# A change to a kernel

A Trainium2 kernel in raw Bass for eight cores. Each change is traced through the code before it is run; then its result is given, and at the end why.

## The inputs

From the reference program:

~~~python
kernel_name = 'mk_seq_preln_d1_jaxref_2048_523892'
def setup_inputs(seed: int = 0):
    np.random.seed(seed)
    _w = jnp.asarray
    def _L0_attn_setup():
        import jax, jax.numpy as jnp
        import numpy as np
        DIM = 2048
        N_HEAD = 16
        HEAD_DIM = DIM // N_HEAD
        key = jax.random.key(seed)
        k1, k2, k3 = jax.random.split(key, 3)
        B, N = (8, 4096)
        x = jax.random.normal(k1, (B, N, DIM), dtype=jnp.float32)
        w_qkv = jax.random.normal(k2, (3 * DIM, DIM), dtype=jnp.float32) * DIM ** (-0.5)
        w_proj = jax.random.normal(k3, (DIM, DIM), dtype=jnp.float32) * DIM ** (-0.5)
        return {'x': x, 'w_qkv': w_qkv, 'w_proj': w_proj}
    _L0_attn_in = _L0_attn_setup()
    def _L0_ffn_setup():
        import jax, jax.numpy as jnp
        import numpy as np
        LHS_BITS = 8
        RHS_BITS = 8
        def fake_quant(x, bits, axes):
            qmax = 2.0 ** (bits - 1) - 1.0
            amax = jnp.max(jnp.abs(x), axis=axes, keepdims=True)
            scale = jnp.where(amax > 0, amax / qmax, jnp.ones_like(amax))
            q = jnp.clip(jnp.round(x / scale), -qmax, qmax) * scale
            return x + jax.lax.stop_gradient(q - x)
        key = jax.random.key(seed)
        k1, k2, k3 = jax.random.split(key, 3)
        B, S, D, F = (4, 2048, 2048, 2048)
        x = jax.random.normal(k1, (B, S, D), dtype=jnp.float32)
        kernel = jax.random.normal(k2, (D, F), dtype=jnp.float32) * (1.0 / np.sqrt(D))
        bias = jax.random.normal(k3, (F,), dtype=jnp.float32) * 0.02
        return {'x': x, 'kernel': kernel, 'bias': bias}
    _L0_ffn_in = _L0_ffn_setup()
    _d = {
        "L0_attn_x": _L0_attn_in["x"],
        "L0_attn_w_qkv": _L0_attn_in["w_qkv"],
        "L0_attn_w_proj": _L0_attn_in["w_proj"],
        "L0_ffn_kernel": _L0_ffn_in["kernel"],
        "L0_ffn_bias": _L0_ffn_in["bias"],
    }
    _x0 = _d["L0_attn_x"]
    _d["L0_attn_x"] = jax.random.normal(jax.random.fold_in(jax.random.key(seed), 1), (1, 8192, 2048), dtype=_x0.dtype)
    del _x0
    return _d
~~~

## The kernel

This version passes the check below.

~~~python
import numpy as np
import ml_dtypes
import concourse.bass as bass
import concourse.mybir as mybir
from concourse.bass_utils import run_bass_kernel_spmd
BF = ml_dtypes.bfloat16
F32 = mybir.dt.float32
BF16 = mybir.dt.bfloat16
I16 = mybir.dt.int16
AF = mybir.ActivationFunctionType
ALU = mybir.AluOpType
AX = mybir.AxisListType
NL, D, H, HD, E = 1024, 2048, 16, 128, 6144
NT, NC, NE, NG = 8, 16, 48, 32
SCALE = float(HD) ** -0.5
EPS = 1e-5
GUARD = 1e-30
Q = 1.0 / 127.0
MAGIC = 12582912.0
NW = 6
HEADE = 4
TAILE = NW
PREP0, PREPN = 8, 4
JOBS = ([(e, 0) for e in range(HEADE)] + [(e, 1) for e in range(HEADE)]
        + [(e, h) for e in range(HEADE, NE - TAILE) for h in range(2)]
        + [(e, 0) for e in range(NE - TAILE, NE)]
        + [(e, 1) for e in range(NE - TAILE, NE)])
NJ = len(JOBS)
JIDX = {jb: j for j, jb in enumerate(JOBS)}
NQ = NJ - TAILE
P0 = TAILE
Y0 = P0 + 32
NS = Y0 + 32
YORD = ([(k, u) for u in range(4) for k in range(2)]
        + [(k, u) for k in range(2, NT) for u in range(4)])
YIDX = {ku: y for y, ku in enumerate(YORD)}
L0, LP = P0 + 5, 6
LASTF = ((0, 2), (2, 3), (3, 4))
LASTC = ((1536, 1792), (1792, 2048), (0, 512), (512, 1024), (1024, 1536))
WP_WITH = {20: (0, 0), 23: (0, 1), 26: (1, 0), 29: (1, 1), 41: (0, 2), 42: (0, 3),
           43: (1, 2), 44: (1, 3), 45: (2, 0), 46: (2, 1), 47: (2, 2)}
SLOTB = (0, 1, 5)
def _qbank(j):
    if j >= NQ:
        return SLOTB[(j - NQ) % 3]
    return j % 5 if j < NQ - 10 else j % 3
QBANK = [_qbank(j) for j in range(NJ)]
QPREV = [max([i for i in range(j) if QBANK[i] == QBANK[j]], default=None)
         for j in range(NJ)]
def build_program():
    nc = bass.Bass("TRN2", target_bir_lowering=False)
    d_xatt = nc.dram_tensor("x_att", [NL, D], F32, kind="ExternalInput").ap()
    d_xres = nc.dram_tensor("x_res", [NL, D], F32, kind="ExternalInput").ap()
    d_wqkv = nc.dram_tensor("wqkv", [128 * NE, D], F32, kind="ExternalInput").ap()
    d_wp = nc.dram_tensor("wp", [512, 8192], F32, kind="ExternalInput").ap()
    d_wk = nc.dram_tensor("wk", [D, D], F32, kind="ExternalInput").ap()
    d_bias = nc.dram_tensor("bias", [1, D], F32, kind="ExternalInput").ap()
    d_ident = nc.dram_tensor("ident", [128, 128], BF16, kind="ExternalInput").ap()
    d_neg = nc.dram_tensor("neg", [128, 128], BF16, kind="ExternalInput").ap()
    d_out = nc.dram_tensor("out", [NL, D], F32, kind="ExternalOutput").ap()
    d_kq = nc.dram_tensor("kq_spill", [512, 8192], BF16).ap()
    d_bq = nc.dram_tensor("bq_spill", [1, D], F32).ap()
    BASE = 16640
    def A(name, shape, dt, offset):
        return nc.alloc_sbuf_tensor_at(name, shape, dt, offset=BASE + offset)
    aT = A("aT", [128, 16384], BF16, offset=0)
    qT = A("qT", [128, 16384], BF16, offset=32768)
    kT = A("kT", [128, 16384], BF16, offset=65536)
    vT = A("vT", [128, 16384], BF16, offset=98304)
    wpq = [A(f"wpq{u}", [128, 8192], BF16,
             offset=131072 + 16384 * u) for u in range(4)]
    wqb = [A(f"wqb{i}", [128, 2048], BF16, offset=180224 + 4096 * i)
           for i in range(NW)]
    Ebuf = [A(f"Ebuf{i}", [128, 512], BF16, offset=204800 + 1024 * i)
            for i in range(2)]
    aTT = [A(f"aTT{i}", [128, 512], BF16, offset=206848 + 1024 * i)
           for i in range(2)]
    ident = A("ident", [128, 128], BF16, offset=210944)
    neg = A("neg", [128, 128], BF16, offset=211200)
    cols = A("cols", [128, 312], F32, offset=211456)
    xbuf = [A(f"xbuf{t}", [128, 2048], F32,
              offset=(131072 + 8192 * t) if t < 6 else (65536 + 8192 * (t - 6)))
            for t in range(NT)]
    abuf = [A(f"abuf{i}", [128, 2048], BF16, offset=81920 + 4096 * i)
            for i in range(4)]
    wkf = [A(f"wkf{i}", [128, 2048], F32, offset=163840 + 8192 * i)
           for i in range(2)]
    kqr = [A(f"kqr{i}", [128, 2048], BF16, offset=155648 + 4096 * i)
           for i in range(2)]
    wkz = A("wkz", [128, 2048], F32, offset=139264)
    bia = A("bia", [128, 2048], F32, offset=65536)
    kM = A("kM", [128, 128], F32, offset=204800)
    kMT = A("kMT", [128, 128], F32, offset=205312)
    kE = A("kE", [128, 256], F32, offset=205824)
    kRow = [A(f"kRow{i}", [128, 256], F32, offset=206848 + 2048 * i)
            for i in range(2)]
    kSm = A("kSm", [128, 32], F32, offset=207872)
    sT = qT
    xqT = A("xqT", [128, 16384], BF16, offset=32768)
    yI = A("yI", [128, 16384], I16, offset=32768)
    xr = A("xr", [128, 16384], F32, offset=65536)
    kq = [A(f"kq{u}", [128, 8192], BF16,
            offset=16384 if u == 0 else 131072 + 16384 * (u - 1))
          for u in range(4)]
    V8 = [A(f"V8{i}", [128, 2048], BF16, offset=4096 * i) for i in range(2)]
    zb = A("zb", [128, 2048], F32, offset=8192)
    qx = A("qx", [128, 2048], BF16, offset=196608)
    bqb = A("bqb", [128, 2048], F32, offset=0)
    tt = [A(f"tt{i}", [128, 2048], F32,
            offset=180224 + 8192 * i if i < 2 else 200704) for i in range(3)]
    def cc(i, n=1):
        return cols[:, i:i + n]
    C_BN = [0, 24]
    C_BN2 = [48, 72]
    C_MV = [96 + 2 * t for t in range(8)]
    C_RS = [112 + t for t in range(8)]
    C_NB = [120 + t for t in range(8)]
    C_KA, C_KS, C_KR = 128, 129, 130
    C_NM = [164, 168]
    C_DEN = [180, 184]
    C_RD = [188, 192]
    C_MV2 = [196 + 2 * t for t in range(8)]
    C_NMU = [212 + t for t in range(8)]
    C_RS2 = [220 + t for t in range(8)]
    C_AM = [228 + t for t in range(8)]
    C_SC = [287 + t for t in range(8)]
    C_RR = [244 + t for t in range(8)]
    C_SX = [252 + t for t in range(8)]
    C_YM = [260, 262]
    C_SY = [268 + t for t in range(8)]
    C_RY = [276 + t for t in range(8)]
    C_EPS = 284
    C_NHALF = 285
    pF = [nc.alloc_psum_tensor(f"pF{i}", [128, 512], F32) for i in range(6)]
    pH = [nc.alloc_psum_tensor(f"pH{i}", [128, 1024], BF16) for i in range(2)]
    sems, cnt = {}, {}
    def S_(name):
        if name not in sems:
            sems[name] = nc.semaphore(name).__enter__()
            cnt[name] = 0
        return sems[name]
    def inc(instr, name, k=1):
        h = S_(name)
        instr.then_inc(h, k)
        cnt[name] += k
        return (name, cnt[name])
    def wt(eng, handle):
        eng.wait_ge(S_(handle[0]), handle[1])
    def xr_half(b, h):
        c0 = 8192 * h + 1024 * b
        return xr[:, c0:c0 + 1024]
    def xr_quarter(b, u):
        c0 = 8192 * (u // 2) + 1024 * b + 512 * (u % 2)
        return xr[:, c0:c0 + 512]
    def xr_cols(b, c0, c1):
        o = 8192 * (c0 // 1024) + 1024 * b + c0 % 1024
        return xr[:, o:o + c1 - c0]
    def xr_tile(b):
        return xr.rearrange("p (h b c) -> p b h c", h=2, b=8)[:, b, :, :]
    def y_int(k):
        return yI[:, 2048 * k:2048 * (k + 1)]
    def halves(tile):
        return tile.rearrange("p (h c) -> p h c", h=2)
    def qkv_dst(e, h):
        T = (qT, kT, vT)[e // 16]
        return T.rearrange("p (x i t) -> p i x t", x=512, i=16, t=2)[
            :, e % 16, 256 * h:256 * h + 256, :]
    def qkv_src(j):
        return pF[QBANK[j]][:, :].rearrange("p (x t) -> p x t", x=256, t=2)
    def at_dst(t, hb):
        n0 = 128 * (t % 4)
        return aT.rearrange("p (h c n) -> p h c n", h=2, c=NC)[
            :, t // 4, 8 * hb:8 * hb + 8, n0:n0 + 128]
    def wait_job_evac(eng, j):
        if j % 2 == 0:
            eng.wait_ge(S_("qEvV"), j // 2 + 1)
        else:
            eng.wait_ge(S_("qEvS"), j // 2 + 1)
    with nc.Block() as blk:
        @blk.sync
        def _(sync):
            for t in range(NT):
                inc(sync.dma_start(xbuf[t][:, :],
                                   d_xatt[128 * t:128 * (t + 1), :]),
                    f"xL{t}", 16)
                if t == 0:
                    inc(sync.dma_start(ident[:, :], d_ident[:, :]), "cL", 16)
            inc(sync.dma_start(neg[:, :], d_neg[:, :]), "cN", 16)
            sync.wait_ge(S_("qMM"), 4)
            inc(sync.dma_start(wkf[0][:, :], d_wk[0:128, :]), "kL0", 16)
            inc(sync.dma_start(wkf[1][:, :], d_wk[128:256, :]), "kL1", 16)
            sync.wait_ge(S_("qMM"), 5)
            inc(sync.dma_start(bia[:, :], d_bias.partition_broadcast(128)),
                "bL", 16)
            sync.wait_ge(S_("bQ"), 1)
            inc(sync.dma_start(d_bq[:, :], bia[0:1, :]), "bSt", 16)
            for ft in range(NC):
                sync.wait_ge(S_("kZ"), ft + 1)
                if ft + 2 < NC:
                    inc(sync.dma_start(
                        wkf[ft % 2][:, :],
                        d_wk[128 * (ft + 2):128 * (ft + 3), :]),
                        f"kL{ft % 2}", 16)
                u, f4 = ft // 4, ft % 4
                sync.wait_ge(S_("kQ"), ft + 1)
                inc(sync.dma_start(
                    d_kq[128 * u:128 * (u + 1), 2048 * f4:2048 * (f4 + 1)],
                    kqr[ft % 2][:, :]), f"kSp{ft % 2}", 16)
            def v_transpose(b):
                if b == 0:
                    sync.wait_ge(S_("qEvV"), NQ // 2)
                    sync.wait_ge(S_("qEvS"), NQ // 2)
                elif b == 4:
                    sync.wait_ge(S_("qEvV"), NJ // 2)
                    sync.wait_ge(S_("qEvS"), NJ // 2)
                if b >= 2:
                    sync.wait_ge(S_("tO"), 4 * b - 4)
                inc(sync.dma_start_transpose(
                    V8[b % 2].rearrange("p (c n) -> p c n", c=NC),
                    vT[:, 2048 * b:2048 * (b + 1)]), f"vT{b}", 16)
            def l_transpose(b):
                sync.wait_ge(S_("lQ"), 2 * b + 2)
                inc(sync.dma_start_transpose(
                    xqT[:, 2048 * b:2048 * (b + 1)].rearrange(
                        "p (c n) -> p c n", c=NC), qx[:, :]), f"lT{b}", 16)
            def kq_load(u):
                if u == 0:
                    sync.wait_ge(S_("kSp0"), 128)
                    sync.wait_ge(S_("kSp1"), 128)
                    sync.wait_ge(S_("qMM"), NJ)
                else:
                    sync.wait_ge(S_("pMM"), 28 + u)
                inc(sync.dma_start(kq[u][:, :], d_kq[128 * u:128 * (u + 1), :]),
                    f"kqL{u}", 16)
            def out_store(k):
                sync.wait_ge(S_("yR"), k + 1)
                if k == NT - 2:
                    sync.wait_ge(S_("yRg"), 1)
                inc(sync.dma_start(
                    d_out[128 * k:128 * (k + 1), :].rearrange(
                        "p (h c) -> p h c", h=2), xr_tile(k)), "oS", 16)
            for b in range(5):
                v_transpose(b)
            kq_load(0)
            l_transpose(0)
            v_transpose(5)
            v_transpose(6)
            l_transpose(1)
            v_transpose(7)
            l_transpose(2)
            sync.wait_ge(S_("tO"), NG)
            sync.wait_ge(S_("bSt"), 16)
            inc(sync.dma_start(bqb[:, :], d_bq.partition_broadcast(128)),
                "bqL", 16)
            kq_load(1)
            l_transpose(3)
            kq_load(2)
            kq_load(3)
            l_transpose(4)
            out_store(0)
            l_transpose(5)
            out_store(1)
            l_transpose(6)
            out_store(2)
            out_store(3)
            l_transpose(7)
            for k in range(4, NT - 1):
                out_store(k)
            k = NT - 1
            for i, (c0, c1) in enumerate(LASTC):
                sync.wait_ge(S_("yRq"), i + 1)
                inc(sync.dma_start(
                    d_out[128 * k:128 * (k + 1), c0:c1],
                    xr_cols(k, c0, c1)), "oS", 16)
            sync.wait_ge(S_("oS"), 16 * (NT + 4))
        @blk.gpsimd
        def _(g):
            def wq_load(e):
                inc(g.dma_start(wqb[e % NW][:, :],
                                d_wqkv[128 * e:128 * (e + 1), :]),
                    f"wL{e % NW}", 16)
            def wp_load(u, i):
                inc(g.dma_start(wpq[u][:, 2048 * i:2048 * (i + 1)],
                                d_wp[128 * u:128 * (u + 1),
                                     2048 * i:2048 * (i + 1)]),
                    f"wpL{u}", 16)
            def rstd(t):
                g.wait_ge(S_("aVar"), t + 1)
                h = inc(g.tensor_tensor(cc(C_RS[t]), cc(C_MV[t] + 1), cc(C_NHALF),
                                        ALU.pow), "aRs")
                if t < 4:
                    wt(g, h)
                    g.wait_ge(S_("aMu"), t + 1)
                    inc(g.tensor_tensor(cc(C_NB[t]), cc(C_NB[t]), cc(C_RS[t]),
                                        ALU.mult), "aRs")
            g.wait_ge(S_("vNh"), 1)
            rstd(0)
            for e in range(NE):
                if e < 5:
                    g.wait_ge(S_(f"xL{e + 1}"), 16)
                if e >= NW:
                    g.wait_ge(S_("qMM"), JIDX[(e - NW, 1)] + 1)
                wq_load(e)
                if e < 5:
                    rstd(e + 1)
                if e == 5:
                    rstd(6)
                    rstd(7)
                if e == 41:
                    g.wait_ge(S_("kSp0"), 128)
                    g.wait_ge(S_("kSp1"), 128)
                if e in WP_WITH:
                    wp_load(*WP_WITH[e])
            def norm(n):
                g.wait_ge(S_("vRc"), n + 1)
                e3 = Ebuf[n % 2].rearrange("p (j n) -> p j n", j=4)
                rb = cc(C_RD[n % 2], 4).unsqueeze(2).broadcast_to([128, 4, 128])
                inc(g.tensor_tensor(e3, e3, rb, ALU.mult), "gNm")
            wp_load(2, 3)
            for n in range(NG):
                norm(n)
                if n < 4:
                    g.wait_ge(S_("qMM"), JIDX[(NE - TAILE + n, 1)] + 1)
                    wp_load(3, n)
            k = NT - 2
            g.wait_ge(S_("yZ"), k + 1)
            h1 = xr_half(k, 1)
            h = inc(g.tensor_scalar(tt[k % 3][:, 1024:2048], y_int(k)[:, 1024:2048],
                                    cc(C_SY[k]), None, ALU.mult), "gS")
            wt(g, h)
            inc(g.tensor_tensor(h1, h1, tt[k % 3][:, 1024:2048], ALU.add), "yRg")
        @blk.scalar
        def _(s):
            def norm(t):
                s.wait_ge(S_("aRs"), 2 * t + 2)
                inc(s.activation(abuf[t % 4][:, :], xbuf[t][:, :], AF.Identity,
                                 bias=cc(C_NB[t]), scale=cc(C_RS[t])), "aN")
            def at_evac(t):
                s.wait_ge(S_("aT"), 2 * t + 2)
                src = pH[1][:, :].rearrange("p (c n) -> p c n", c=8)
                inc(s.copy(at_dst(t, 1), src), "aEvS")
            def q_evac(j):
                e, h = JOBS[j]
                s.wait_ge(S_("qMM"), j + 1)
                if e == 16:
                    s.wait_ge(S_("bSt"), 16)
                if e < 16:
                    inc(s.activation(qkv_dst(e, h), qkv_src(j), AF.Copy,
                                     scale=SCALE), "qEvS")
                else:
                    inc(s.copy(qkv_dst(e, h), qkv_src(j)), "qEvS")
            def k_round(ft):
                s.wait_ge(S_("kSc"), ft + 1)
                if ft >= 1:
                    s.wait_ge(S_("kQ"), ft)
                inc(s.activation(wkz.rearrange("p (c n) -> p c n", c=NC),
                                 wkf[ft % 2].rearrange("p (n c) -> p c n", c=NC),
                                 AF.Copy, bias=MAGIC), "kZ")
            def exps(g):
                s.wait_ge(S_("vMx"), g + 1)
                if g >= 2:
                    s.wait_ge(S_("vTr"), g - 1)
                for j in range(4):
                    cs = slice(128 * j, 128 * (j + 1))
                    i = s.activation(Ebuf[g % 2][:, cs], pF[3 + g % 2][:, cs],
                                     AF.Exp, bias=cc(C_NM[g % 2] + j),
                                     accum_out=cc(C_DEN[g % 2] + j))
                inc(i, "sEx")
            def mask(g):
                if g == 0:
                    s.wait_ge(S_("cN"), 16)
                    s.wait_ge(S_("qEvV"), (NQ - 10) // 2)
                if g >= 2:
                    s.wait_ge(S_("sEx"), g - 1)
                inc(s.copy(pF[3 + g % 2].rearrange("p (j n) -> p j n", j=4),
                           neg[:, :].unsqueeze(1).broadcast_to([128, 4, 128])), "sMk")
            def xres_load(b):
                s.wait_ge(S_("tS"), 4 * b + 4)
                s.wait_ge(S_(f"vT{b}"), 16)
                inc(s.dma_start(
                    xr_tile(b), d_xres[128 * b:128 * (b + 1), :].rearrange(
                        "p (h c) -> p h c", h=2)), f"xrL{b}", 16)
            def st_evac(g):
                s.wait_ge(S_("tO"), g + 1)
                inc(s.copy(sT[:, 512 * g:512 * (g + 1)], pF[2][:, :]), "sSt")
            def l_center(b, h):
                cs = slice(1024 * h, 1024 * (h + 1))
                if h == 0:
                    s.wait_ge(S_("lMu"), b + 1)
                    if b >= 1:
                        s.wait_ge(S_("lQ"), 2 * b)
                inc(s.activation(zb[:, cs], xr_half(b, h), AF.Identity,
                                 bias=cc(C_NMU[b])), "lC")
            def l_rstd(b):
                h = inc(s.activation(cc(C_RS2[b]), cc(C_MV2[b] + 1), AF.Ln,
                                     bias=cc(C_EPS)), "sS")
                wt(s, h)
                inc(s.activation(cc(C_RS2[b]), cc(C_RS2[b]), AF.Exp,
                                 scale=-0.5), "lRs")
            def l_round(b, h):
                cs = slice(1024 * h, 1024 * (h + 1))
                if h == 0:
                    s.wait_ge(S_("lR"), b + 1)
                inc(s.activation(zb[:, cs], zb[:, cs], AF.Copy,
                                 bias=MAGIC, scale=cc(C_RR[b])), "lZ")
            def y_round(k):
                s.wait_ge(S_("yS"), k + 1)
                inc(s.activation(y_int(k), tt[k % 3][:, :], AF.Relu,
                                 scale=cc(C_RY[k])), "yZ")
            s.wait_ge(S_("aVar0"), 1)
            inc(s.activation(cc(C_EPS + 2), cc(C_EPS), AF.Ln), "sS")
            norm(0)
            norm(1)
            at_evac(0)
            norm(2)
            at_evac(1)
            norm(3)
            at_evac(3)
            at_evac(4)
            q_evac(1)
            at_evac(5)
            at_evac(6)
            q_evac(3)
            at_evac(7)
            for j in range(4, NQ):
                if j % 2 == 1:
                    q_evac(j)
                ft, ph = (j - PREP0) // PREPN, (j - PREP0) % PREPN
                if ph == 3 and 0 <= ft < NC:
                    k_round(ft)
                if j in (NQ - 5, NQ - 3):
                    mask((j - NQ + 5) // 2)
            for sl in range(NS + 2):
                if 1 <= sl <= TAILE and (NQ + sl - 1) % 2 == 1:
                    q_evac(NQ + sl - 1)
                b, r = (sl - L0) // LP, (sl - L0) % LP
                if 0 <= b < NT:
                    if r < 2:
                        l_center(b, r)
                    if 3 <= r < 5:
                        l_round(b, r - 3)
                if sl < NG:
                    exps(sl)
                if 2 <= sl < NG + 2:
                    st_evac(sl - 2)
                if sl < NG and sl % 4 == 3:
                    xres_load(sl // 4)
                if sl + 2 < NG:
                    mask(sl + 2)
                if 0 <= b < NT and r == 0:
                    l_rstd(b)
                r = sl - Y0 - 5
                if r in (3, 4):
                    y_round(r - 3)
                if r >= 8 and r % 4 == 0 and r // 4 < NT - 1:
                    y_round(r // 4)
            k = NT - 1
            s.wait_ge(S_("yS"), NT)
            for c0, c1 in LASTC[1:]:
                cs = slice(c0, c1)
                inc(s.activation(y_int(k)[:, cs], tt[k % 3][:, cs], AF.Relu,
                                 scale=cc(C_RY[k])), "yQ")
        @blk.vector
        def _(v):
            def stats(t):
                v.wait_ge(S_(f"xL{t}"), 16)
                c0 = C_BN[t % 2]
                for q4 in range(4):
                    h = inc(v.bn_stats(cc(c0 + 6 * q4, 6),
                                       xbuf[t][:, 512 * q4:512 * (q4 + 1)]),
                            "vS")
                wt(v, h)
                h = inc(v.bn_aggr(cc(C_MV[t], 2), cc(c0, 24)), "vS")
                wt(v, h)
                inc(v.tensor_scalar(cc(C_MV[t] + 1), cc(C_MV[t] + 1), EPS, None,
                                    ALU.add), "aVar")
                if t < 4:
                    inc(v.tensor_scalar(cc(C_NB[t]), cc(C_MV[t]), -1.0, None,
                                        ALU.mult), "aMu")
            def norm(t):
                v.wait_ge(S_("aRs"), t + 5)
                v.wait_ge(S_("aT"), 2 * (t - 3))
                inc(v.tensor_scalar(abuf[t % 4][:, :], xbuf[t][:, :], cc(C_MV[t]),
                                    cc(C_RS[t]), ALU.subtract, ALU.mult), "aN")
            def at_evac(t, both=False):
                v.wait_ge(S_("aT"), 2 * t + 1)
                src = pH[0][:, :].rearrange("p (c n) -> p c n", c=8)
                inc(v.tensor_copy(at_dst(t, 0), src), "aEvV")
                if both:
                    v.wait_ge(S_("aT"), 2 * t + 2)
                    src = pH[1][:, :].rearrange("p (c n) -> p c n", c=8)
                    inc(v.tensor_copy(at_dst(t, 1), src), "aEvS")
            def q_evac(j):
                e, h = JOBS[j]
                v.wait_ge(S_("qMM"), j + 1)
                if e == 16:
                    v.wait_ge(S_("bSt"), 16)
                if e < 16:
                    inc(v.tensor_scalar(qkv_dst(e, h), qkv_src(j), SCALE, None,
                                        ALU.mult), "qEvV")
                else:
                    inc(v.tensor_copy(qkv_dst(e, h), qkv_src(j)), "qEvV")
            def scale_of(amax, sc, rc, name):
                h = inc(v.tensor_scalar(sc, amax, Q, GUARD, ALU.mult, ALU.max),
                        "vS")
                wt(v, h)
                return inc(v.reciprocal(rc, sc), name)
            def bias_quant():
                v.wait_ge(S_("bL"), 16)
                h = inc(v.reduce_max(cc(C_KA), bia[:, :], AX.X,
                                     apply_absolute_value=True), "vS")
                wt(v, h)
                h = scale_of(cc(C_KA), cc(C_KS), cc(C_KR), "vS")
                wt(v, h)
                h = inc(v.tensor_scalar(bia[:, :], bia[:, :],
                                        cc(C_KR), MAGIC, ALU.mult, ALU.add),
                        "vS")
                wt(v, h)
                inc(v.tensor_scalar(bia[:, :], bia[:, :], MAGIC,
                                    cc(C_KS), ALU.subtract, ALU.mult), "bQ")
            def k_scale(ft):
                v.wait_ge(S_(f"kL{ft % 2}"), 16 * (ft // 2 + 1))
                w3 = wkf[ft % 2].rearrange("p (n c) -> p n c", c=NC)
                h = inc(v.reduce_max(kM[:, :], w3, AX.X,
                                     apply_absolute_value=True), "vS")
                wt(v, h)
                h = inc(v.transpose(kMT[:, :], kM[:, :]), "vS")
                wt(v, h)
                h = inc(v.tensor_reduce(
                    kSm[:, 0:4], kMT.rearrange("p (j n) -> p j n", j=4), AX.X,
                    ALU.max), "vS")
                wt(v, h)
                for q in range(1, 4):
                    h = inc(v.tensor_copy(kSm[0:32, 4 * q:4 * q + 4],
                                          kSm[32 * q:32 * q + 32, 0:4]), "vS")
                wt(v, h)
                h = inc(v.tensor_reduce(
                    kSm[0:32, 16:20],
                    kSm[0:32, 0:16].rearrange("p (q j) -> p j q", q=4), AX.X,
                    ALU.max), "vS")
                wt(v, h)
                h = inc(v.tensor_scalar(kSm[0:32, 20:24], kSm[0:32, 16:20], Q,
                                        GUARD, ALU.mult, ALU.max), "vS")
                wt(v, h)
                h = inc(v.reciprocal(kSm[0:32, 24:28], kSm[0:32, 20:24]), "vS")
                wt(v, h)
                for q in range(1, 4):
                    h = inc(v.tensor_copy(kSm[32 * q:32 * q + 32, 20:28],
                                          kSm[0:32, 20:28]), "vS")
                wt(v, h)
                h = inc(v.tensor_copy(
                    kE.rearrange("p (j n) -> p j n", j=8),
                    kSm[:, 20:28].unsqueeze(2).broadcast_to([128, 8, 32])),
                    "vS")
                wt(v, h)
                return inc(v.transpose(kRow[ft % 2][:, :], kE[:, :]), "vS")
            def k_mult(ft, h):
                wt(v, h)
                w3 = wkf[ft % 2].rearrange("p (n c) -> p n c", c=NC)
                rb = kRow[ft % 2][:, 128:256].unsqueeze(2).broadcast_to([128, 128, NC])
                inc(v.tensor_tensor(w3, w3, rb, ALU.mult), "kSc")
            def k_quant(ft):
                v.wait_ge(S_("kZ"), ft + 1)
                if ft >= 2:
                    v.wait_ge(S_(f"kSp{ft % 2}"), 16 * (ft // 2))
                inc(v.scalar_tensor_tensor(
                    kqr[ft % 2].rearrange("p (c n) -> p c n", c=NC),
                    wkz.rearrange("p (c n) -> p c n", c=NC), MAGIC,
                    kRow[ft % 2][:, 0:128].unsqueeze(1).broadcast_to([128, NC, 128]),
                    ALU.subtract, ALU.mult), "kQ")
            def row_max(g):
                v.wait_ge(S_("tS"), g + 1)
                inc(v.tensor_reduce(
                    cc(C_NM[g % 2], 4),
                    pF[3 + g % 2].rearrange("p (j n) -> p j n", j=4), AX.X,
                    ALU.max, negate=True), "vMx")
            def a_recip(g):
                v.wait_ge(S_("sEx"), g + 1)
                if g >= 2:
                    v.wait_ge(S_("gNm"), g - 1)
                inc(v.reciprocal(cc(C_RD[g % 2], 4), cc(C_DEN[g % 2], 4)),
                    "vRc")
            def a_transp(g):
                v.wait_ge(S_("gNm"), g + 1)
                if g >= 2:
                    v.wait_ge(S_("tO"), g - 1)
                inc(v.transpose(aTT[g % 2][:, :], Ebuf[g % 2][:, :]), "vTr")
            def p_evac(b, u):
                v.wait_ge(S_("pMM"), 4 * b + u + 1)
                if u == 0:
                    v.wait_ge(S_(f"xrL{b}"), 16)
                xq4 = xr_quarter(b, u)
                h = inc(v.tensor_tensor(xq4, pF[SLOTB[(P0 + 4 * b + u) % 3]][:, :], xq4,
                                        ALU.add), "pEv")
                wt(v, h)
                return inc(v.bn_stats(cc(C_BN2[b % 2] + 6 * u, 6), xq4), "vS")
            def l_mean(b, h):
                wt(v, h)
                h = inc(v.bn_aggr(cc(C_MV2[b], 2), cc(C_BN2[b % 2], 24)), "vS")
                wt(v, h)
                inc(v.tensor_scalar(cc(C_NMU[b]), cc(C_MV2[b]), -1.0, None,
                                    ALU.mult), "lMu")
            def l_max(b, h):
                cs = slice(1024 * h, 1024 * (h + 1))
                v.wait_ge(S_("lC"), 2 * b + h + 1)
                return inc(v.reduce_max(cc(C_AM[b] + 8 * h), zb[:, cs], AX.X,
                                        apply_absolute_value=True), "vS")
            def l_scale(b, h0, h1):
                wt(v, h0)
                wt(v, h1)
                h = inc(v.tensor_tensor(cc(C_AM[b]), cc(C_AM[b]),
                                        cc(C_AM[b] + 8), ALU.max), "vS")
                wt(v, h)
                scale_of(cc(C_AM[b]), cc(C_SC[b]), cc(C_RR[b]), "lR")
                v.wait_ge(S_("lRs"), b + 1)
                inc(v.tensor_tensor(cc(C_SX[b]), cc(C_SC[b]), cc(C_RS2[b]),
                                    ALU.mult), "lSx")
            def l_quant(b, h):
                cs = slice(1024 * h, 1024 * (h + 1))
                v.wait_ge(S_("lZ"), 2 * b + h + 1)
                if b >= 1 and h == 0:
                    v.wait_ge(S_(f"lT{b - 1}"), 16)
                inc(v.tensor_scalar(qx[:, cs], zb[:, cs], MAGIC, None,
                                    ALU.subtract), "lQ")
            def y_evac(k, u):
                y = YIDX[(k, u)]
                v.wait_ge(S_("yMM"), y + 1)
                if u == 0:
                    v.wait_ge(S_("lSx"), k + 1)
                if k == 0 and u == 0:
                    v.wait_ge(S_("bqL"), 16)
                cs = slice(512 * u, 512 * (u + 1))
                return inc(v.scalar_tensor_tensor(
                    tt[k % 3][:, cs], pF[y % 4][:, :], cc(C_SX[k]),
                    bqb[:, cs], ALU.mult, ALU.add), "yEv")
            def y_scale(k, h):
                wt(v, h)
                h = inc(v.reduce_max(cc(C_YM[k % 2]), tt[k % 3][:, :], AX.X),
                        "vS")
                wt(v, h)
                scale_of(cc(C_YM[k % 2]), cc(C_SY[k]), cc(C_RY[k]), "yS")
            def y_add_half(k):
                v.wait_ge(S_("yZ"), k + 1)
                h0 = xr_half(k, 0)
                inc(v.scalar_tensor_tensor(h0, y_int(k)[:, 0:1024], cc(C_SY[k]), h0,
                                           ALU.mult, ALU.add), "yR")
            def y_add(k):
                v.wait_ge(S_("yZ"), k + 1)
                inc(v.scalar_tensor_tensor(xr_tile(k), halves(y_int(k)),
                                           cc(C_SY[k]), xr_tile(k), ALU.mult,
                                           ALU.add), "yR")
            inc(v.memset(cc(C_EPS), EPS), "aVar0")
            inc(v.memset(cc(C_NHALF), -0.5), "vNh")
            inc(v.memset(aTT[0][:, :], 0.0), "vZ")
            stats(0)
            stats(1)
            at_evac(0)
            stats(2)
            at_evac(1)
            stats(3)
            at_evac(2, both=True)
            stats(4)
            at_evac(3)
            norm(4)
            q_evac(0)
            stats(5)
            at_evac(4)
            norm(5)
            at_evac(5)
            stats(6)
            norm(6)
            q_evac(2)
            stats(7)
            at_evac(6)
            norm(7)
            at_evac(7)
            for j in range(4, NQ):
                if j % 2 == 0:
                    q_evac(j)
                ft, ph = (j - PREP0) // PREPN, (j - PREP0) % PREPN
                if ph == 0 and 0 <= ft < NC:
                    h_ks = k_scale(ft)
                if ph == 1 and 1 <= ft <= NC:
                    k_quant(ft - 1)
                if ph == 2 and 0 <= ft < NC:
                    k_mult(ft, h_ks)
                if j == PREP0 + 1:
                    bias_quant()
            for sl in range(NS + 1):
                if sl < NG:
                    row_max(sl)
                if 1 <= sl <= NG:
                    a_transp(sl - 1)
                f = sl - 1
                if 0 <= f < TAILE and (NQ + f) % 2 == 0:
                    q_evac(NQ + f)
                if P0 <= f < Y0:
                    b, u = (f - P0) // 4, (f - P0) % 4
                    h_bn = p_evac(b, u)
                    if u == 3:
                        l_mean(b, h_bn)
                if Y0 <= f < NS - 1:
                    k, u = YORD[f - Y0]
                    h_ev = y_evac(k, u)
                    if u == 3 and k < NT - 1:
                        y_scale(k, h_ev)
                    if k == NT - 1 and u >= 1:
                        if u == 1:
                            wt(v, h_ev)
                            h_y0 = inc(v.reduce_max(
                                cc(C_YM[k % 2] + 1), tt[k % 3][:, 0:1024], AX.X),
                                "vS")
                        if u == 2:
                            wt(v, h_ev)
                            h_y1 = inc(v.reduce_max(
                                cc(C_YM[k % 2] + 2), tt[k % 3][:, 1024:1536],
                                AX.X), "vS")
                if sl < NG:
                    a_recip(sl)
                b, r = (sl - L0) // LP, (sl - L0) % LP
                if 0 <= b < NT:
                    if r == 1:
                        h_l0 = l_max(b, 0)
                    elif r == 2:
                        l_scale(b, h_l0, l_max(b, 1))
                    elif r >= 4:
                        l_quant(b, r - 4)
                r = sl - Y0 - 7
                if r in (3, 4):
                    y_add(r - 3)
                if r >= 8 and r % 4 == 0 and r // 4 < NT - 2:
                    y_add(r // 4)
                if sl == NS - 2:
                    y_add_half(NT - 2)
            k = NT - 1
            for h2, (f0, f1) in enumerate(LASTF):
                if h2 == 2:
                    wt(v, h_y2)
                    h = inc(v.reduce_max(cc(C_YM[k % 2]), cc(C_YM[k % 2] + 1, 4),
                                         AX.X), "vS")
                    wt(v, h)
                    h_y4 = inc(v.tensor_scalar(cc(C_YM[k % 2]), cc(C_YM[k % 2]), Q,
                                               GUARD, ALU.mult, ALU.max), "vS")
                v.wait_ge(S_("yMM"), 4 * NT + h2)
                cs = slice(1536 + 128 * f0, 1536 + 128 * f1)
                h_ev = inc(v.scalar_tensor_tensor(
                    tt[k % 3][:, cs], pF[3 + h2][:, 0:128 * (f1 - f0)], cc(C_SX[k]),
                    bqb[:, cs], ALU.mult, ALU.add), "yEv")
                wt(v, h_ev)
                h_y2 = inc(v.reduce_max(cc(C_YM[k % 2] + 3 + h2),
                                        tt[k % 3][:, cs], AX.X), "vS")
            wt(v, h_y4)
            wt(v, h_y2)
            h = inc(v.tensor_scalar(cc(C_SY[k]), cc(C_YM[k % 2] + 5), Q,
                                    cc(C_YM[k % 2]), ALU.mult, ALU.max), "vS")
            wt(v, h)
            wt(v, inc(v.reciprocal(cc(C_RY[k]), cc(C_SY[k])), "yS"))
            for i, (c0, c1) in enumerate(LASTC):
                if i == 0:
                    h = inc(v.tensor_scalar(y_int(k)[:, c0:c1], tt[k % 3][:, c0:c1],
                                            cc(C_RY[k]), 0.0, ALU.mult, ALU.max),
                            "vS")
                    wt(v, h)
                else:
                    v.wait_ge(S_("yQ"), i)
                xp = xr_cols(k, c0, c1)
                inc(v.scalar_tensor_tensor(xp, y_int(k)[:, c0:c1], cc(C_SY[k]), xp,
                                           ALU.mult, ALU.add), "yRq")
        @blk.tensor
        def _(tn):
            def a_transpose(t):
                tn.wait_ge(S_("aN"), t + 1)
                for hb in range(2):
                    if t >= 1:
                        tn.wait_ge(S_("aEvV" if hb == 0 else "aEvS"), t)
                    for j in range(8):
                        c = 8 * hb + j
                        tr = tn.transpose(pH[hb][:, 128 * j:128 * (j + 1)],
                                          abuf[t % 4][:, 128 * c:128 * (c + 1)],
                                          ident[:, :])
                    inc(tr, "aT")
            def q_part(j, c0, c1):
                e, h = JOBS[j]
                if c0 == 0:
                    if h == 0:
                        tn.wait_ge(S_(f"wL{e % NW}"), 16 * (e // NW + 1))
                    if QPREV[j] is not None:
                        wait_job_evac(tn, QPREV[j])
                for c in range(c0, c1):
                    mm = tn.matmul(pF[QBANK[j]][:, :],
                                   wqb[e % NW][:, 128 * c:128 * (c + 1)],
                                   aT[:, 8192 * h + 512 * c:
                                      8192 * h + 512 * (c + 1)],
                                   start=(c == 0), stop=(c == NC - 1))
                if c1 == NC:
                    inc(mm, "qMM")
            def q_tiles(j, t0, t1, a=0, b=NC):
                e, h = JOBS[j]
                tn.wait_ge(S_(f"wL{e % NW}"), 16)
                if t0 == 0 and QPREV[j] is not None:
                    wait_job_evac(tn, QPREV[j])
                tn.wait_ge(S_("aEvV"), 4 * h + t1)
                tn.wait_ge(S_("aEvS"), 4 * h + t1)
                for c in range(a, b):
                    c0 = 8192 * h + 512 * c
                    mm = tn.matmul(pF[QBANK[j]][:, 128 * t0:128 * t1],
                                   wqb[e % NW][:, 128 * c:128 * (c + 1)],
                                   aT[:, c0 + 128 * t0:c0 + 128 * t1],
                                   start=(c == 0), stop=(c == NC - 1))
                if t1 == 4 and b == NC:
                    inc(mm, "qMM")
            def scores(g):
                if g == 0:
                    tn.wait_ge(S_("qEvV"), NQ // 2)
                    tn.wait_ge(S_("qEvS"), NQ // 2)
                if g == 16:
                    tn.wait_ge(S_("qEvV"), NJ // 2)
                    tn.wait_ge(S_("qEvS"), NJ // 2)
                tn.wait_ge(S_("sMk"), g + 1)
                for j in range(4):
                    out = pF[3 + g % 2][:, 128 * j:128 * (j + 1)]
                    c0 = 512 * g + 128 * j
                    mm = tn.matmul(out, qT[:, c0:c0 + 128], kT[:, c0:c0 + 128],
                                   start=False, stop=True, skip_group_check=True)
                inc(mm, "tS")
            def av(g):
                tn.wait_ge(S_("vTr"), g + 1)
                if g % 4 == 0:
                    tn.wait_ge(S_(f"vT{g // 4}"), 16)
                if g >= 1:
                    tn.wait_ge(S_("sSt"), g)
                for j in range(4):
                    cs = slice(128 * j, 128 * (j + 1))
                    c0 = 512 * (g % 4) + 128 * j
                    mm = tn.matmul(pF[2][:, cs],
                                   V8[(g // 4) % 2][:, c0:c0 + 128],
                                   aTT[g % 2][:, cs], start=True, stop=True)
                inc(mm, "tO")
            def p_part(b, u, c0, c1):
                f = P0 + 4 * b + u
                if c0 == 0:
                    if u == 0:
                        tn.wait_ge(S_("sSt"), 4 * b + 3)
                    if b == 0:
                        tn.wait_ge(S_(f"wpL{u}"), 64)
                    if f - 3 < P0:
                        wait_job_evac(tn, NQ + f - 3)
                    else:
                        tn.wait_ge(S_("pEv"), f - 3 - P0 + 1)
                for m in range(c0, c1):
                    if u == 0 and m == 12:
                        tn.wait_ge(S_("sSt"), 4 * b + 4)
                    mm = tn.matmul(pF[SLOTB[f % 3]][:, :],
                                   sT[:, 2048 * b + 128 * m:
                                      2048 * b + 128 * (m + 1)],
                                   wpq[u][:, 512 * m:512 * (m + 1)],
                                   start=(m == 0), stop=(m == NC - 1))
                if c1 == NC:
                    inc(mm, "pMM")
            def y_part(k, u, c0, c1):
                y = YIDX[(k, u)]
                if c0 == 0:
                    if u == 0:
                        tn.wait_ge(S_(f"lT{k}"), 16)
                    if k == 0:
                        tn.wait_ge(S_(f"kqL{u}"), 16)
                    if y == 1:
                        tn.wait_ge(S_("pEv"), 32)
                    if y == 0:
                        tn.wait_ge(S_("pEv"), 31)
                        tn.wait_ge(S_("sSt"), NG)
                        tn.wait_ge(S_("sEx"), NG)
                    if y >= 4:
                        tn.wait_ge(S_("yEv"), y - 3)
                w = kq[u].rearrange("p (f c n) -> p c f n", f=4, c=NC, n=128)
                for c in range(c0, c1):
                    mm = tn.matmul(pF[y % 4][:, :],
                                   xqT[:, 2048 * k + 128 * c:
                                       2048 * k + 128 * (c + 1)],
                                   w[:, c, :, :],
                                   start=(c == 0), stop=(c == NC - 1))
                if c1 == NC:
                    inc(mm, "yMM")
            def y_last():
                k, u = NT - 1, 3
                w = kq[u].rearrange("p (f c n) -> p c f n", f=4, c=NC, n=128)
                for h, (f0, f1) in enumerate(LASTF):
                    if h == 0:
                        tn.wait_ge(S_("yEv"), 4 * NT - 4)
                    elif h == 1:
                        tn.wait_ge(S_("sEx"), NG)
                    else:
                        tn.wait_ge(S_("pEv"), 32)
                    for c in range(NC):
                        mm = tn.matmul(pF[3 + h][:, 0:128 * (f1 - f0)],
                                       xqT[:, 2048 * k + 128 * c:
                                           2048 * k + 128 * (c + 1)],
                                       w[:, c, f0:f1, :],
                                       start=(c == 0), stop=(c == NC - 1))
                    inc(mm, "yMM")
            def warm(n):
                for i in range(n):
                    tn.matmul(pF[5][:, :], aTT[0][:, 0:128], aTT[0][:, :],
                              start=True, stop=True)
            tn.wait_ge(S_("vZ"), 1)
            warm(43)
            tn.wait_ge(S_("cL"), 16)
            for t in range(3):
                a_transpose(t)
                warm(9 if t < 2 else 7)
            q_tiles(0, 0, 3, 0, 12)
            a_transpose(3)
            q_tiles(0, 0, 3, 12, NC)
            q_tiles(0, 3, 4)
            q_part(1, 0, 8)
            a_transpose(4)
            q_part(1, 8, NC)
            q_tiles(4, 0, 1)
            q_tiles(5, 0, 1)
            q_part(2, 0, 8)
            a_transpose(5)
            q_part(2, 8, NC)
            q_tiles(6, 0, 2)
            q_tiles(4, 1, 2)
            q_tiles(5, 1, 2)
            q_part(3, 0, 8)
            a_transpose(6)
            q_part(3, 8, NC)
            q_tiles(7, 0, 2)
            q_tiles(4, 2, 3)
            q_tiles(5, 2, 3)
            a_transpose(7)
            q_tiles(6, 2, 3)
            q_tiles(7, 2, 3)
            for j in range(4, 8):
                q_tiles(j, 3, 4)
            for j in range(8, NQ):
                q_part(j, 0, NC)
            for sl in range(NS):
                if 1 <= sl < NG:
                    scores(sl)
                for half in range(2):
                    c0, c1 = 8 * half, 8 * half + 8
                    if sl == 0 and half == 1:
                        scores(0)
                    if sl < P0:
                        q_part(NQ + sl, c0, c1)
                    elif sl < Y0:
                        p_part((sl - P0) // 4, (sl - P0) % 4, c0, c1)
                    elif sl < NS - 1:
                        y_part(*YORD[sl - Y0], c0, c1)
                    elif half == 0:
                        y_last()
                    if half == 1 and 2 <= sl <= NG + 1:
                        av(sl - 2)
    return nc
_CACHE = {}
def _host_inputs(L0_attn_x, L0_attn_w_qkv, L0_attn_w_proj, L0_ffn_kernel,
                 L0_ffn_bias):
    x = np.ascontiguousarray(np.asarray(L0_attn_x, dtype=np.float32)[0])
    Wqkv = np.asarray(L0_attn_w_qkv, dtype=np.float32)
    Wqkv = np.ascontiguousarray(
        Wqkv.reshape(NE, 128, NC, 128).transpose(0, 3, 2, 1)).reshape(128 * NE, D)
    Wp = np.asarray(L0_attn_w_proj, dtype=np.float32).reshape(4, 512, NC, 128)
    Wp = np.ascontiguousarray(Wp.transpose(0, 3, 2, 1)).reshape(512, 8192)
    Wk = np.asarray(L0_ffn_kernel, dtype=np.float32).reshape(NC, 128, NC, 128)
    Wk = np.ascontiguousarray(Wk.transpose(2, 1, 3, 0)).reshape(D, D)
    biasr = np.ascontiguousarray(
        np.asarray(L0_ffn_bias, dtype=np.float32).reshape(1, D))
    ident = np.eye(128, dtype=np.float32).astype(BF)
    m = np.full((128, 128), -1e30, dtype=np.float32)
    tok = 2 * (np.arange(128) // 32) + np.arange(128) % 2
    m[tok[:, None] == tok[None, :]] = 0.0
    neg = m.astype(BF)
    a2 = np.arange(2)
    a4 = np.arange(4)
    a8 = np.arange(8)
    a16 = np.arange(16)
    toks = (128 * a8[:, None, None] + a16[None, :, None]
            + 16 * a8[None, None, :]).reshape(-1)
    in_maps, rows_all = [], []
    for k in range(8):
        rows = (a16[None, None, :, None] * 512 + 64 * k
                + 8 * a8[:, None, None, None] + 2 * a4[None, :, None, None]
                + a2[None, None, None, :]).reshape(-1)
        rows_all.append(rows)
        in_maps.append({
            "x_att": np.ascontiguousarray(x[1024 * k + toks]),
            "x_res": np.ascontiguousarray(x[rows]),
            "wqkv": Wqkv, "wp": Wp, "wk": Wk, "bias": biasr,
            "ident": ident, "neg": neg,
        })
    return in_maps, rows_all
def kernel(L0_attn_x, L0_attn_w_qkv, L0_attn_w_proj, L0_ffn_kernel, L0_ffn_bias):
    in_maps, rows_all = _host_inputs(L0_attn_x, L0_attn_w_qkv, L0_attn_w_proj,
                                     L0_ffn_kernel, L0_ffn_bias)
    if "p" not in _CACHE:
        _CACHE["p"] = build_program()
    res = run_bass_kernel_spmd(_CACHE["p"], in_maps, core_ids=list(range(8)))
    out = np.empty((1, 8192, 2048), dtype=np.float32)
    for k in range(8):
        out[0, rows_all[k]] = res.results[k]["out"]
    return out
~~~

## The check

Each version is built for the chip and then run in the instruction-level simulator with its race detector on. The run must end, and the outputs must be finite and agree with the reference within bounds. A version can fail by a data race, a semaphore race, a deadlock, NaN or inf, wrong values, a read of memory that it has not written, or a refusal by the build. The simulator fills memory that was never written with NaN and refuses most reads of bytes that still belong to an earlier tile. The race detector takes semaphore waits and drains, with what follows from them, as order. Queue order serves between TensorE's matmuls and transposes, except in the row-tile case below; on another engine it does not order a compute instruction's write after an earlier compute instruction's read, whatever the distance. It also counts as data races, when nothing orders them, two engines on one PSUM bank and 32-partition quadrant, reads included; two matmuls from different row tiles of one tiling mode into one bank and quadrant; and two Pool instructions in which different Q7 cores both read or both write the same 16 partitions, the cores being counted from each operand's start partition. A wait on an engine's compute instruction covers its earlier compute instructions. Most reads of SBUF or PSUM bytes last written under another tensor's name are refused, padding included.

## Change 1, to the kernel above

~~~diff
--- before.py
+++ after.py
@@ -279,6 +279,11 @@
                 inc(g.dma_start(wqb[e % NW][:, :],
                                 d_wqkv[128 * e:128 * (e + 1), :]),
                     f"wL{e % NW}", 16)
+            def wq_half(e, i):
+                inc(g.dma_start(wqb[e][:, 1024 * i:1024 * (i + 1)],
+                                d_wqkv[128 * e:128 * (e + 1),
+                                       1024 * i:1024 * (i + 1)]),
+                    f"wL{e}" if i else f"wH{e}", 16)
             def wp_load(u, i):
                 inc(g.dma_start(wpq[u][:, 2048 * i:2048 * (i + 1)],
                                 d_wp[128 * u:128 * (u + 1),
@@ -300,7 +305,11 @@
                     g.wait_ge(S_(f"xL{e + 1}"), 16)
                 if e >= NW:
                     g.wait_ge(S_("qMM"), JIDX[(e - NW, 1)] + 1)
-                wq_load(e)
+                if e < HEADE:
+                    wq_half(e, 0)
+                    wq_half(e, 1)
+                else:
+                    wq_load(e)
                 if e < 5:
                     rstd(e + 1)
                 if e == 5:
@@ -335,7 +344,11 @@
                 s.wait_ge(S_("aRs"), 2 * t + 2)
                 inc(s.activation(abuf[t % 4][:, :], xbuf[t][:, :], AF.Identity,
                                  bias=cc(C_NB[t]), scale=cc(C_RS[t])), "aN")
-            def at_evac(t):
+            def at_evac(t, both=False):
+                if both:
+                    s.wait_ge(S_("aT"), 2 * t + 1)
+                    src = pH[0][:, :].rearrange("p (c n) -> p c n", c=8)
+                    inc(s.copy(at_dst(t, 0), src), "aEvV")
                 s.wait_ge(S_("aT"), 2 * t + 2)
                 src = pH[1][:, :].rearrange("p (c n) -> p c n", c=8)
                 inc(s.copy(at_dst(t, 1), src), "aEvS")
@@ -415,7 +428,7 @@
             norm(2)
             at_evac(1)
             norm(3)
-            at_evac(3)
+            at_evac(3, both=True)
             at_evac(4)
             q_evac(1)
             at_evac(5)
@@ -479,6 +492,7 @@
                                         ALU.mult), "aMu")
             def norm(t):
                 v.wait_ge(S_("aRs"), t + 5)
+                v.wait_ge(S_("aN"), t)
                 v.wait_ge(S_("aT"), 2 * (t - 3))
                 inc(v.tensor_scalar(abuf[t % 4][:, :], xbuf[t][:, :], cc(C_MV[t]),
                                     cc(C_RS[t]), ALU.subtract, ALU.mult), "aN")
@@ -660,11 +674,10 @@
             stats(3)
             at_evac(2, both=True)
             stats(4)
-            at_evac(3)
             norm(4)
             q_evac(0)
+            at_evac(4)
             stats(5)
-            at_evac(4)
             norm(5)
             at_evac(5)
             stats(6)
@@ -779,11 +792,16 @@
                                           abuf[t % 4][:, 128 * c:128 * (c + 1)],
                                           ident[:, :])
                     inc(tr, "aT")
+            def wait_weights(e, c0, c1):
+                if e < HEADE and c0 < 8:
+                    tn.wait_ge(S_(f"wH{e}"), 16)
+                if e >= HEADE or c1 > 8:
+                    tn.wait_ge(S_(f"wL{e % NW}"), 16 * (e // NW + 1))
             def q_part(j, c0, c1):
                 e, h = JOBS[j]
+                if h == 0 and (c0 == 0 or e < HEADE):
+                    wait_weights(e, c0, c1)
                 if c0 == 0:
-                    if h == 0:
-                        tn.wait_ge(S_(f"wL{e % NW}"), 16 * (e // NW + 1))
                     if QPREV[j] is not None:
                         wait_job_evac(tn, QPREV[j])
                 for c in range(c0, c1):
@@ -796,7 +814,7 @@
                     inc(mm, "qMM")
             def q_tiles(j, t0, t1, a=0, b=NC):
                 e, h = JOBS[j]
-                tn.wait_ge(S_(f"wL{e % NW}"), 16)
+                wait_weights(e, a, b)
                 if t0 == 0 and QPREV[j] is not None:
                     wait_job_evac(tn, QPREV[j])
                 tn.wait_ge(S_("aEvV"), 4 * h + t1)
@@ -907,17 +925,17 @@
             tn.wait_ge(S_("cL"), 16)
             for t in range(3):
                 a_transpose(t)
-                warm(9 if t < 2 else 7)
-            q_tiles(0, 0, 3, 0, 12)
+                warm(9 if t < 2 else 3)
+            q_tiles(0, 0, 3, 0, 8)
             a_transpose(3)
-            q_tiles(0, 0, 3, 12, NC)
+            q_tiles(0, 0, 3, 8, NC)
             q_tiles(0, 3, 4)
             q_part(1, 0, 8)
             a_transpose(4)
             q_part(1, 8, NC)
             q_tiles(4, 0, 1)
+            q_part(2, 0, 8)
             q_tiles(5, 0, 1)
-            q_part(2, 0, 8)
             a_transpose(5)
             q_part(2, 8, NC)
             q_tiles(6, 0, 2)
~~~

### Trace

1. Hunks in diff order.
 - New `wq_half(e, i)`: cast DMA of 1024 columns into `wqb[e]`, on new semaphore `wH{e}` (i=0) or `wL{e}` (i=1).
 - The load loop uses two halves for e<4.
 - Scalar `at_evac` gains `both`, reading `pH[0]` and incrementing `aEvV`.
 - Scalar calls `at_evac(3, both=True)`.
 - Vector `norm(t)` gains a wait `aN >= t`.
 - Vector drops `at_evac(3)`, and `at_evac(4)` moves ahead of `stats(5)`.
 - New `wait_weights`, used in `q_part` and `q_tiles`.
 - The tensor prologue has warm(3), job 0 split at c=8, and `q_part(2,0,8)` moved ahead of `q_tiles(5,0,1)`.

2. Half loads. For e=0, i=0 writes `wqb[0][:, 0:1024]` from `d_wqkv[0:128, 0:1024]`, and i=1 writes columns 1024:2048. The fp32 to bf16 cast is issued from the Pool queue, and the Trainium skill's DMA page allows casting only there. Chunk c uses weight columns 128c to 128c+127, so c<8 is exactly half 0 and c>=8 exactly half 1. Each half has its own semaphore, so neither DMA can fill the other's count. This matters because the same page warns that two DMAs in flight sharing one semaphore can satisfy a wait early.

3. Does every reader wait for the right half?
 - `q_tiles(0,0,3,0,8)`: c0=0, c1=8, so it waits `wH0 >= 16` only and reads c 0..7.
 - `q_tiles(0,0,3,8,16)`: c0=8 skips wH; c1=16 waits `wL0 >= 16`.
 - `q_tiles(0,3,4)`: defaults 0..16, waits both.
 - `q_part(1,0,8)`: e=1, h=0, waits `wH1`. `q_part(1,8,16)`: c0 is not 0 but `e < HEADE` holds, so it waits `wL1 >= 16`.
 - Jobs 2 and 3 behave the same way. Jobs 4..7 are (0..3, 1), all run through `q_tiles` with a=0, b=16, and wait both.
 - Job 8 is e=4, h=0: `wL4 >= 16`, whole load. At e=6 slot 0 has received 16 from half 1 and 16 from `wq_load(6)`, and the wait is 16*(6//6+1)=32. At e=47, slot 5 waits 16*8=128, and the loads 5, 11, ..., 47 are eight. The counts agree.

4. Can the reload of a slot overtake a half? `wq_load(6)` waits `qMM >= JIDX[(0,1)]+1 = 5`. Job 4 completes on the tensor engine after waits on wH0 and wL0, so both earlier writes and all reads are ordered. Slots 1, 2 and 3 wait for qMM 6, 7 and 8 in the same way.

5. Shared semaphore `aEvV` now has two incrementing engines. Is each count tied to one producer? Vector evacuates t=0,1,2, giving 1..3. Scalar's hb 0 of t=3 waits `aT >= 7`. The seventh `aT` increment follows `tn.wait_ge(aEvV, 3)` in `a_transpose(3)`, so the scalar increment is always the fourth. Vector's `at_evac(4)` waits `aT >= 9`, which follows tensor's wait `aEvV >= 4` at t=4, so it is always the fifth. A wait for 3, 4 or 5 can be met by one set only. For `aEvS`, vector's third at t=2 follows `aT >= 6`, behind `aEvS >= 2`; scalar's fourth needs `aT >= 8`, behind `aEvS >= 3`. No semaphore race there.

6. PSUM bank of `pH[0]`. Vector reads t=2, tensor rewrites after `aEvV >= 3`, scalar reads after `aT >= 7`, tensor rewrites after `aEvV >= 4`, vector reads after `aT >= 9`. Each handover has a wait in both directions, so no two engines meet on the bank. Scalar's `s.copy` from bf16 PSUM to bf16 SBUF has the form already used for `pH[1]`, and ScalarE may read PSUM at any dtype. The destination `at_dst(3, 0)` is chunks 0..7, tokens 384..511 of half 0, written by nobody else.

7. The dropped vector `at_evac(3)` carried a wait `aT >= 7`, which implied `aN >= 4`. What relied on it? Vector's `norm(4)` increments `aN` to 5. Without an order against scalar's `norm(3)`, tensor's `aN >= 4` could be met by the wrong four. The added `v.wait_ge(S_("aN"), t)` is 4 for t=4 and restores it. For t=5, 6, 7 it waits on vector's own prior increments. The write of `abuf[0]` waits `aT >= 2`, covering the transposes of t=0; for t=7, `aT >= 8` covers `abuf[3]`. The inputs `C_RS[4]` come under `aRs >= 9`: two each for t=0..3 plus one.

8. Deadlock walk.
 - Scalar runs norm 0, 1, evac 0, norm 2, evac 1, norm 3, evac 3. `norm(3)` needs `aRs >= 8`, from Pool's `rstd(3)` at e=2, which needs `stats(3)`.
 - Vector after `at_evac(2, both)` runs `stats(4)`, then `norm(4)`, needing `rstd(4)` at Pool's e=3; that waits for `aVar >= 5` from `stats(4)`.
 - `q_evac(0)` needs qMM 1. Tensor's `q_tiles(0,3,4)` needs `aEvV` and `aEvS` at 4, both from scalar's evac 3, which does not wait on vector past t=2.
 - Tensor then runs `q_part(1,0,8)`, then `a_transpose(4)` needing aN 5: `norm(4)` comes before `q_evac(0)` on vector. Scalar evac 4 and vector evac 4 follow.
 - `q_tiles(4,0,1)` needs both counts at 5: met.

9. Does moving `stats(5)` behind `at_evac(4)` starve Pool? `rstd(5)` sits at e=4, after loads 0..4. Vector's path to `stats(5)` needs only job 0 and `a_transpose(4)`, which use weights 0 and 1. Those loads precede any wait on `aVar` 6. Then `norm(5)` gives aN 6 for `a_transpose(5)`, reached after `q_part(2,0,8)` (wH2) and `q_tiles(5,0,1)`, whose previous job 0 is evacuated. Later: `q_tiles(6,0,2)` needs counts of 6 and job 1's evacuation; scalar does `q_evac(1)` then evac 5. `q_tiles(7,0,2)` needs `q_evac(2)`, placed after `norm(6)` on vector, which unblocks `a_transpose(6)` beforehand. `norm(7)` follows `at_evac(6)`, whose `aT >= 13` is met before `a_transpose(7)`. No cycle appears.

10. Accumulation groups. `q_part(2,0,8)` leaves bank 2 open while `q_tiles(5,0,1)` uses bank 0; different banks, so `start` there cannot clear job 2's bits. Job 0's group stays open over `a_transpose(3)`, which writes `pH` only. `q_tiles(0,3,4)` starts in bank 0 only after the 0..383 group is closed. The qMM order remains 0, 1, 2, 3, then 4..7, so evacuation counts keep their meaning. `warm(3)` only writes `pF[5]` fewer times.

11. Weighing. Four extra semaphores are a small growth, and no memory grows. The riskiest new access is scalar's read of `pH[0]` at t=3 with its shared `aEvV` increment; it is closed by `s.wait_ge(S_("aT"), 2 * t + 1)` together with tensor's per-t wait on `aEvV`. Next is vector's earlier `norm(4)`, closed by the added `aN` wait. No open fault remains, so the forecast is a pass.

Verdict before the run: it passes the check (chance of passing: 93 in 100).

### Result

The version passed the check. It also gave the right result on a Trainium2 chip.

## Why change 1 passed

A near version failed with a semaphore race:

~~~text
SemaphoreRace: DVE (I-1154) increments semaphore 174:aN from 4 to 5 and is not ordered after PE (I-2629)'s wait for it >= 4, which can be met by Activation (I-493) (incremented it to 4) and also by this update: on hardware the wait may pass after either.
~~~

From that version to this one:

~~~diff
--- before.py
+++ after.py
@@ -493,4 +493,5 @@
             def norm(t):
                 v.wait_ge(S_("aRs"), t + 5)
+                v.wait_ge(S_("aN"), t)
                 v.wait_ge(S_("aT"), 2 * (t - 3))
                 inc(v.tensor_scalar(abuf[t % 4][:, :], xbuf[t][:, :], cc(C_MV[t]),
~~~

The place most easily broken is the handover of `aN` from Activation to DVE. `a_transpose(3)` waits `aN >= 4`, which should mean that Activation's `norm(0)` to `norm(3)` are done. In the kernel before the change, vector's `at_evac(3)` stood ahead of `norm(4)` and waited `aT >= 7`. The seventh `aT` increment comes from `a_transpose(3)` itself, so DVE's first `aN` increment followed PE's wait.

The change gives that evacuation to Activation through `at_evac(3, both=True)`, and the order goes with it. What is left on DVE does not replace it: `at_evac(2, both=True)` reaches only `aT >= 6`, `norm(4)` itself asks only `aT >= 2`, and `aRs >= 9` comes from Pool without waiting for Activation's `norm(3)`.

`v.wait_ge(S_("aN"), t)` closes this from the other side. At t=4, DVE cannot increment before Activation has brought `aN` to 4, so DVE's update cannot stand in for the missing fourth.

The near version differs by that one line. Its message names the pair: DVE's step from 4 to 5, and PE's wait for >= 4, which Activation's step to 4 can also meet. The rule, that an increment which a wait did not count but which could stand in for one that it counted must be ordered after that wait or after the increments that it counted, comes from the message and from this version's pass.

The trace in hindsight. The forecast was right. Step 7 decided it: it asked what relied on the removed wait `aT >= 7`, found "tensor's `aN >= 4` could be met by the wrong four", and closed it with the added `aN` wait, which is the near version's fault. Step 11 ranked scalar's read of `pH[0]` above this place; the near run shows that the `aN` handover needed its own line. Steps 5, 6, 8 and 9 left the shared `aEvV` count, the bank handover and the new vector order as forecasts; the simulator's pass agrees with them, and the right result on the chip is a separate run. No step rested on left-out lines.

To carry over. When a block moves to another engine, list what its removed wait ordered besides its own data, above all the point where a shared semaphore passes from one incrementing engine to the next, and find the line that restores that order.
